# A change to a kernel

A Trainium2 kernel in raw Bass. Each change is traced through the code before it is run; then its result is given, and at the end why.

## The inputs

From the reference program:

~~~python
kernel_name = 'mk_macaron_d2_jaxref_r8_5c5668'
~~~

The reference program's inputs, by name, type and shape:

~~~text
L0_attn_x: float32 [4, 512, 128]
L0_attn_W_q: float32 [1024, 128]
L0_attn_W_k: float32 [1024, 128]
L0_attn_W_v: float32 [1024, 128]
L0_attn_W_o: float32 [128, 1024]
L0_ffn_Wg: float32 [128, 8]
L0_ffn_bg: float32 [8]
L0_ffn_W1: float32 [8, 128, 512]
L0_ffn_b1: float32 [8, 512]
L0_ffn_W2: float32 [8, 512, 128]
L0_ffn_b2: float32 [8, 128]
L1_attn_W_Q: float32 [128, 128]
L1_attn_W_K: float32 [128, 128]
L1_attn_W_V: float32 [128, 128]
L1_attn_W_K_prime: float32 [128, 128]
L1_attn_W_O: float32 [128, 128]
L1_attn_alpha: float32 []
L1_ffn_Wqkv: float32 [6, 128, 3072]
L1_ffn_q_scale: float32 [6, 64]
L1_ffn_k_scale: float32 [6, 64]
L1_ffn_Wo: float32 [6, 1024, 128]
L1_ffn_ln_g: float32 [6, 128]
L1_ffn_ln_b: float32 [6, 128]
L1_ffn_W1: float32 [6, 128, 682]
L1_ffn_b1: float32 [6, 682]
L1_ffn_W2: float32 [6, 341, 128]
L1_ffn_b2: float32 [6, 128]
~~~

## The kernel

This version passes the check below. Parts that the changes do not touch are left out, as marked.

~~~python
from contextlib import ExitStack
import numpy as np
import concourse.bass as bass
from concourse import mybir
ALU = mybir.AluOpType
ACT = mybir.ActivationFunctionType
AX_X = mybir.AxisListType.X
F32 = mybir.dt.float32
BF16 = mybir.dt.bfloat16
P = 128
D = 128
SEQS, T = 4, 512
TILES = T // P
NTOK = SEQS * T
LN_EPS = 1e-5
EXPERTS, HID = 8, 512
HBLK = HID // P
LIN_HEADS, LIN_DK = 16, 64
DEPTH, HEADS, DH, WINDOW = 6, 16, 64, 32
INNER = HEADS * DH
# ... lines 21 to 23 left out
FF = int(D * 4 * 2 / 3)
FBLK = -(-FF // P)
# ... lines 26 to 58 left out
    def sem(name):
        used.append(nc.alloc_semaphore(f"{stage}_{name}"))
        return used[-1]
    return sem
def layernorm_block(nc, M, src, dst, name, shifted=None, full=None):
    WIDE = 32
    with ExitStack() as ctx:
        sem = stage_semaphores(nc, ctx, name)
        sb = lambda n, s: ctx.enter_context(nc.sbuf_tensor(f"{name}_{n}", s, F32))
        mean_full, centred, squared, var_full, step, rstd_full, out_ready, opened = (
            sem(n) for n in ("mean_full", "centred", "squared", "var_full", "step", "rstd_full", "out_ready", "opened"))
        sq = sb("sq", [P, SEQS, T])
        var, rstd, tmp = (sb(n, [P, SEQS * TILES]) for n in ("var", "rstd", "tmp"))
# ... lines 72 to 96 left out
        if full is not None:
# ... lines 98 to 104 left out
            def _(pool):
                pool.wait_ge(M.full_loaded, 16 * M.full_dmas)
                pool.tensor_scalar(M.f_other[:, :], M.sel[:, SUM_ROW:SUM_ROW + 1], -1.0, 1.0, ALU.mult, ALU.add).then_inc(M.f_folded, 1)
                pool.tensor_scalar(M.f_coefs[:, 1:2], M.alpha[:, :], -1.0, 1.0, ALU.mult, ALU.add).then_inc(M.f_folded, 1)
# ... lines 109 to 113 left out
                pool.tensor_tensor(M.f_coefs[:, :], M.f_coefs[:, :], M.f_other[:, :].broadcast_to([P, 2]), ALU.mult).then_inc(M.f_folded, 1)
                pool.wait_ge(M.f_folded, 4)
                pool.tensor_tensor(M.f_coefs[:, :], M.f_coefs[:, :], M.sel[:, SUM_ROW:SUM_ROW + 1].broadcast_to([P, 2]),
                                   ALU.add).then_inc(M.f_prepared, 1)
# ... lines 118 to 125 left out
        def _(act):
            for s in range(SEQS):
                act.wait_ge(centred, s + 1)
                act.activation(sq[:, s, :], dst[:, seq(s)], ACT.Square).then_inc(squared, 1)
        @block.vector
        def _(dve):
            for s in range(SEQS):
                dve.wait_ge(mean_full, s + 1)
                dve.tensor_tensor(dst[:, seq(s)], src[:, seq(s)], MEAN[s], ALU.subtract).then_inc(centred, 1)
            dve.wait_ge(var_full, 1)
# ... lines 136 to 147 left out
def expert_block(nc, M, W, name, layers):
# ... lines 149 to 153 left out
    with ExitStack() as ctx:
        sem = stage_semaphores(nc, ctx, name)
        sb = lambda n, s, d=F32: ctx.enter_context(nc.sbuf_tensor(f"{name}_{n}", s, d))
# ... lines 157 to 168 left out
        halves = sb("halves", [P, 2, 2, INNER])
# ... lines 170 to 178 left out
        spread = sb("spread", [P, 2, NTOK])
# ... lines 180 to 256 left out
        def _(act):
# ... lines 258 to 269 left out
            for s in range(SEQS):
                act.wait_ge(logits_full, s + 1)
                act.activation(prob[:, seq(s)], ACC[s][0:EXPERTS, :], ACT.Sigmoid, bias=M.bg[:, :]).then_inc(prob_ready, 1)
            for i in range(UNITS):
# ... lines 274 to 277 left out
                act.activation(hid[:, i % HELD, :], HB[i % 4], ACT.Relu,
                               bias=M.b1[:, e * HBLK + k:e * HBLK + k + 1]).then_inc(relu_done, 1)
# ... lines 280 to 282 left out
        def _(pool):
            def rest_of_tokens(s):
                pool.wait_ge(x_cut, s + 1)
                pool.tensor_tensor(x_lo[:, seq(s)], M.xh[:, seq(s)], x_bits[:, seq(s)], ALU.subtract).then_inc(x_split, 1)
            def rest_of_weights(e):
# ... lines 288 to 290 left out
                pool.tensor_tensor(w_lo[:, e % 2, :], w1[:, e % 2, :], w_bits[:, :], ALU.subtract).then_inc(w_split, 1)
# ... lines 292 to 294 left out
            def rest_of_chunk(c):
                pool.wait_ge(chunk_cut, c + 1)
                pool.tensor_tensor(halves[:, c % 2, 1, :], raw[:, c % 2, :], halves[:, c % 2, 0, :],
                                   ALU.subtract).then_inc(chunk_split, 1)
            def store_chunk(c):
                L, k = CHUNKS[c]
                pool.wait_ge(chunk_split, c + 1)
                pool.dma_start(M.parted[L, :, k, :, :], halves[:, c % 2, :, :]).then_inc(chunk_stored[c % 2], 16)
# ... lines 303 to 319 left out
        def _(dve):
# ... lines 321 to 359 left out
            for s in range(SEQS):
                dve.wait_ge(second_done, UNITS - (SEQS - 1 - s) * HBLK)
                dve.scalar_tensor_tensor(out=M.x[:, seq(s)], in0=ACC[s], scalar=0.5, in1=M.x[:, seq(s)],
                                         op0=ALU.mult, op1=ALU.add).then_inc(x_updated, 1)
def linear_attention_block(nc, M):
    with ExitStack() as ctx:
        sem = stage_semaphores(nc, ctx, "lin")
        sb = lambda n, s, d=F32: ctx.enter_context(nc.sbuf_tensor(f"lin_{n}", s, d))
# ... lines 368 to 382 left out
        def _(pe):
# ... lines 384 to 398 left out
            for s in range(SEQS):
                pe.wait_ge(copied_qk, s + 1)
                for i in range(TILES):
                    mm = pe.transpose(B[s][:, i * P:(i + 1) * P], M.xh[:, (s * TILES + i) * P:(s * TILES + i + 1) * P],
                                      M.ident[:, :])
# ... lines 404 to 440 left out
        def _(dve):
# ... lines 442 to 452 left out
            for s in range(SEQS):
                dve.wait_ge(out_full, s + 1)
                dve.tensor_tensor(M.x[:, s * T:(s + 1) * T], M.x[:, s * T:(s + 1) * T], B[s][:, :],
                                  ALU.add).then_inc(x_updated, 1)
def local_transformer_block(nc, M, W, name):
# ... lines 458 to 460 left out
    with ExitStack() as ctx:
        sem = stage_semaphores(nc, ctx, name)
        sb = lambda n, s, d=F32: ctx.enter_context(nc.sbuf_tensor(f"{name}_{n}", s, d))
# ... lines 464 to 466 left out
        qT_ready, kT_ready, outT_ready, q_squared, k_squared, exp_done, v_ready, pt_ready = (
            sem(n) for n in ("qT_ready", "kT_ready", "outT_ready", "q_squared", "k_squared", "exp_done", "v_ready",
                             "pt_ready"))
        q_rotated, z_attn, max_ready, e_ready, k_rotated, p_summed, recip_ready, p_ready = (
            sem(n) for n in ("q_rotated", "z_attn", "max_ready", "e_ready", "k_rotated", "p_summed", "recip_ready", "p_ready"))
        q_added, q_ready, k_added, k_ready = (
            sem(n) for n in ("q_added", "q_ready", "k_added", "k_ready"))
# ... lines 474 to 485 stand in the diff
        gate_bias_loaded, lin_bias_loaded, norm_loaded = (
            sem(n) for n in ("gate_bias_loaded", "lin_bias_loaded", "norm_loaded"))
# ... lines 488 to 490 left out
        pe_passed, pool_passed, sp_passed = (sem(n) for n in ("pe_passed", "pool_passed", "sp_passed"))
        zs = M.zs
# ... lines 493 to 497 left out
        w2 = sb("w2", [P, FBLK * D])
        vec = sb("vec", [P, 2 * FBLK + 3])
# ... lines 500 to 509 left out
        V2 = sb("V2", [P, KEPT, TILES, T])
        negmax, total, recip = (sb(n, [P, HEADS]) for n in ("negmax", "total", "recip"))
# ... lines 512 to 519 stand in the diff
        def weights(L, k):
            return w_hl[:, (3 * L + PLACE[k]) % SLOTS, :, :]
        pair = lambda b: M.psum[:, b:b + 2, :].rearrange("p a n -> p (a n)")
        WB, XB, YB, FB, ZB = 0, 2, 4, 6, 7
# ... lines 524 to 527 left out
        spread_heads = lambda a, n: a.rearrange("p (c q o) -> p c q o", c=2, o=1).broadcast_to([P, 2, PAIRS, n])
        def upto(L, t, m=1):
            return L * (TS * m) + (t + 1 + CREDIT) * m
        def upto_seq(L, s, m=1):
            return L * (SEQS * m) + (s + 1 + CREDIT) * m
# ... lines 533 to 535 left out
        def lasts(t):
            return t % TILES == TILES - 1
        @block.sync
        def _(sp):
            def load_scales(L):
                sp.dma_start(scales[:, :, :],
                             W["scales"][ds(L, 1), :].broadcast_to([P, 4 * DH]).rearrange("p (a d) -> p a d", d=DH)
# ... lines 543 to 550 left out
            def load_vec(L, a, b, loaded):
                sp.dma_start(vec[:, a:b], W["vec"][ds(L, 1), :, a:b].rearrange("o p n -> p (o n)")).then_inc(loaded, 16)
            def load_values(L, t):
                i, b = t % TILES, (L * TS + t) % KEPT
                sp.wait_ge(v_ready, upto(L, t))
# ... lines 556 to 562 left out
            def refill(L, n):
                if n == 2:
                    sp.wait_ge(y_full, upto(L, -1))
                    sp.sem_inc(sp_passed, 1)
                    load_wo(L)
                if n == 5:
                    sp.wait_ge(xn_ready, upto_seq(L, -1))
                    sp.sem_inc(sp_passed, 1)
                    load_vec(L, 2 * FBLK + 1, 2 * FBLK + 3, norm_loaded)
                if n == 7:
                    sp.wait_ge(gelu_done, upto_seq(L, -1, FBLK))
                    sp.sem_inc(sp_passed, 1)
                    load_vec(L, FBLK + 1, 2 * FBLK + 1, gate_bias_loaded)
                if n == 8:
                    sp.wait_ge(lin_full, upto_seq(L, -1, FBLK))
                    sp.sem_inc(sp_passed, 1)
                    load_w1(L)
                    sp.wait_ge(ffn_full, upto_seq(L, -1))
                    sp.sem_inc(sp_passed, 1)
                    load_w2(L)
                    sp.wait_ge(z_ffn, upto_seq(L, -1))
                    sp.sem_inc(sp_passed, 1)
                    load_vec(L, 0, FBLK + 1, lin_bias_loaded)
            def step(L, n, live, later):
# ... lines 587 to 589 left out
                if n == 1 and live(n):
                    sp.wait_ge(tables_ready, L * 4 + 4)
                    sp.sem_inc(sp_passed, 1)
# ... lines 593 to 595 left out
            load_vec(0, 2 * FBLK + 1, 2 * FBLK + 3, norm_loaded)
            load_vec(0, FBLK + 1, 2 * FBLK + 1, gate_bias_loaded)
            load_w1(0)
            load_w2(0)
            load_vec(0, 0, FBLK + 1, lin_bias_loaded)
# ... lines 601 to 611 left out
        def _(pe):
# ... lines 613 to 626 left out
            def project_k(L, t, full):
# ... lines 628 to 632 left out
                if full:
                    pe.wait_ge(pt_ready, upto(L, t - 3))
                else:
                    pe.wait_ge(k_rotated, upto(L, t - 1))
                    pe.wait_ge(kT_ready, upto(L, t - 2))
                project(XB, L, t, 1, k_full)
            def project_v(L, t, full):
# ... lines 640 to 643 left out
                else:
                    pe.wait_ge(v_ready, upto(L, t - 1))
                project(YB, L, t, 2, v_full)
            def project_q(L, t, full):
                if t == 0:
                    pe.wait_ge(wq_loaded, L * 32 + 32)
                if full:
                    pe.wait_ge(outT_ready, upto(L, t - 3))
# ... lines 652 to 654 left out
            def turn_k(L, t, follows):
# ... lines 656 to 658 left out
                else:
                    pe.wait_ge(pt_ready, upto(L, t - 2))
                turn(XB, qk_k, tk_full)
            def turn_q(L, t, follows):
                pe.wait_ge(q_ready, upto(L, t))
                if follows:
                    pe.wait_ge(v_ready, upto(L, t + 1))
# ... lines 666 to 668 left out
            def scores(L, t):
                i = t % TILES
                pe.wait_ge(qT_ready, upto(L, t))
                for c in range(2):
                    pe.matmul(M.bank[YB + c], M.ident16[:, :],
                              M.mask[:, int(i > 0), :].rearrange("p (o k) -> p o k", o=1).broadcast_to([P, PAIRS, 2 * WINDOW]),
                              start=True, stop=False, skip_group_check=True)
                pe.wait_ge(kT_ready, upto(L, t))
                pe.sem_inc(pe_passed, 1)
# ... lines 678 to 684 left out
            def turn_probs(L, t, follows):
                pe.wait_ge(p_ready, upto(L, t))
                if follows:
                    pe.wait_ge(kT_ready, upto(L, t + 1))
                else:
                    pe.wait_ge(pt_ready, upto(L, t - 1))
                turn(XB, prob, pt_full)
            def values(L, t, follows):
# ... lines 693 to 695 left out
                else:
                    pe.wait_ge(outT_ready, upto(L, t - 1))
                pe.wait_ge(v2_loaded[i], v2_count(L, t))
                pe.wait_ge(pt_ready, upto(L, t))
                pe.sem_inc(pe_passed, 1)
# ... lines 701 to 709 left out
            def output(L, t):
                i, s = t % TILES, t // TILES
                if t == 0:
# ... lines 713 to 749 stand in the diff
                    if t == TILES - 1:
                        pe.wait_ge(w1_loaded, L * 16 + 16)
                    pe.wait_ge(xn_ready, upto_seq(L, s))
                else:
                    pe.wait_ge(gelu_done, upto_seq(L, s, FBLK) - (FBLK - k))
                pe.matmul(M.bank[FB][0:blk(k), :], w1[:, FF + k * P:FF + k * P + blk(k)], xn[:, :],
                          start=True, stop=True).then_inc(gate_full, 1)
            def lin(L, t, k, newest):
                s = t // TILES
                if k == 0:
                    pe.wait_ge(z_attn, upto(L, newest))
                elif k == 1:
                    pe.wait_ge(hid_ready, upto_seq(L, s, FBLK) - 2)
                    pe.wait_ge(z_attn, upto(L, newest))
                else:
                    pe.wait_ge(gelu_done, upto_seq(L, s, FBLK))
                bank = FB if k == 2 else ZB
                pe.matmul(M.bank[bank][0:blk(k), :], w1[:, k * P:k * P + blk(k)], xn[:, :],
                          start=True, stop=True).then_inc(lin_full, 1)
# ... lines 769 to 776 stand in the diff
                                   start=(k == 0), stop=(k == FBLK - 1))
                mm.then_inc(ffn_full, 1)
            def step(L, n, live):
                newest = n - 4 if live(n - 4) else -1
                if live(n):
                    project_k(L, n, live(n - 3))
                if live(n - 4):
# ... lines 784 to 798 stand in the diff
                    turn_k(L, n - 1, live(n))
                    turn_q(L, n - 1, live(n))
                if live(n - 7) and lasts(n - 7):
                    lin(L, n - 7, 0, newest)
                if live(n - 6) and lasts(n - 6):
                    gate(L, n - 6, 0)
# ... lines 805 to 815 stand in the diff
                    scores(L, n - 1)
            pe.wait_ge(cleared, 3)
            for n in range(TS):
                step(0, n, lambda t: t >= 0)
            for L in range(1, DEPTH):
                for n in range(TS):
                    step(L, n, lambda t: True)
            for n in range(9):
# ... lines 824 to 830 stand in the diff
                act.wait_ge(z_cut, L * SEQS + s + 1)
                if L * SEQS + s >= 2:
                    act.wait_ge(q_full, upto(L, (s - 1) * TILES - 1))
                act.activation(z_hi[:, s % 2, :], z_bits[:, :], ACT.Copy).then_inc(z_high, 1)
            def square_q(L, t):
                act.wait_ge(q_full, upto(L, t))
                act.wait_ge(k_totalled, upto(L, t))
                act.activation(sq[:, :], W_, ACT.Square).then_inc(q_squared, 1)
            def square_k(L, t):
                act.wait_ge(k_full, upto(L, t))
                act.wait_ge(q_totalled, upto(L, t - 1))
                act.activation(sq[:, :], X_, ACT.Square).then_inc(k_squared, 1)
            def copy_v(L, t):
# ... lines 844 to 847 left out
                act.activation(V[:, (L * TS + t) % KEPT, :, :].rearrange("p c n -> p (c n)"), Y_, ACT.Copy).then_inc(v_ready, 1)
            def copy_q(L, t):
                act.wait_ge(tq_full, upto(L, t))
                act.activation(qT[:, :, :].rearrange("p q n -> p (q n)"), Y_, ACT.Copy).then_inc(qT_ready, 1)
            def copy_k(L, t):
                i = t % TILES
                act.wait_ge(tk_full, upto(L, t))
                act.activation(kT[:, :, WINDOW + i * P:WINDOW + (i + 1) * P], X_.rearrange("p (q n) -> p q n", n=P),
                               ACT.Copy).then_inc(kT_ready, 1)
            def copy_out(L, t):
                act.wait_ge(pv_full, upto(L, t))
                act.activation(outT[:, :, :, :].rearrange("p c m n -> p (c m n)"), W_, ACT.Copy).then_inc(outT_ready, 1)
            def exponential(L, t):
                act.wait_ge(e_ready, upto(L, t))
                flat = prob[:, :, :, :].rearrange("p q c k -> p (q c k)")
                act.activation(flat, flat, ACT.Exp).then_inc(exp_done, 1)
# ... lines 864 to 877 stand in the diff
                    act.wait_ge(gate_bias_loaded, L * 16 + 16)
                act.wait_ge(gate_full, upto_seq(L, t // TILES, FBLK) - (FBLK - 1 - k))
                act.activation(gg[0:blk(k), k, :], M.bank[FB][0:blk(k), :], ACT.Gelu,
                               bias=vec[0:blk(k), FBLK + 1 + k:FBLK + 2 + k]).then_inc(gelu_done, 1)
# ... lines 882 to 889 stand in the diff
                    square_k(L, n)
                if live(n - 2):
                    exponential(L, n - 2)
                if live(n - 3):
                    copy_out(L, n - 3)
                if live(n - 7) and lasts(n - 7):
# ... lines 896 to 901 stand in the diff
                if live(n - 6) and lasts(n - 6):
                    affine(L, n - 6)
                if live(n - 1):
# ... lines 905 to 916 left out
            for n in range(9):
                step(DEPTH, n, lambda t: t < 0)
# ... lines 919 to 925 stand in the diff
            def load_part(L, k, h, loaded):
                pool.dma_start(weights(L, k)[:, h, :], M.parted[L, :, k, h, :]).then_inc(loaded, 16)
# ... lines 928 to 937 left out
            def root(L, t):
                step = L * (TS * 9) + t * 9
                pool.wait_ge(guess_ready, upto(L, t))
# ... lines 941 to 944 left out
                pool.sem_inc(pool_passed, 1)
                pool.tensor_scalar(ru[:, :], rt[:, :], 0.375, -1.25, ALU.mult, ALU.add).then_inc(root_step, 1)
# ... lines 947 to 949 left out
                pool.sem_inc(pool_passed, 1)
                pool.tensor_scalar(ru[:, :], ru[:, :], 1.875, None, ALU.add).then_inc(root_step, 1)
# ... lines 952 to 958 left out
                pool.sem_inc(pool_passed, 1)
                pool.tensor_scalar(rt[:, :], rt[:, :], -0.5, 1.5, ALU.mult, ALU.add).then_inc(root_step, 1)
                pool.wait_ge(root_step, step + 9)
                pool.tensor_tensor(rn[:, :], rn[:, :], rt[:, :], ALU.mult).then_inc(root_ready, 1)
            def total_of(L, t, rotated, rc, rs, added):
                pool.wait_ge(rotated, upto(L, t))
                pool.tensor_tensor(rc, rc, rs[:, :], ALU.add).then_inc(added, 1)
# ... lines 966 to 971 left out
            def rest_of_tokens(L, s):
# ... lines 973 to 975 left out
                pool.tensor_tensor(z_lo[:, s % 2, :], zs[:, s, 0:T], z_bits[:, :], ALU.subtract).then_inc(z_split, 1)
# ... lines 977 to 980 left out
            def factors(L, first):
                if first == 2:
                    pool.wait_ge(scales_loaded, L * 16 + 16)
                for a in range(first, first + 2):
                    pool.tensor_tensor(rot[:, a, :, :], M.tables[:, a, :, :],
                                       scales[:, a, :].rearrange("p (o d) -> p o d", o=1).broadcast_to([P, TILES, DH]),
# ... lines 987 to 1004 stand in the diff
                if n in (3, 5) and L + 1 < DEPTH:
                    pool.wait_ge(k_full, upto(L, -1))
# ... lines 1007 to 1029 left out
                if live(n - 5) and lasts(n - 5):
# ... lines 1031 to 1036 left out
                    step(L, n, lambda t: True)
            for n in range(5):
                step(DEPTH, n, lambda t: t < 0)
# ... lines 1040 to 1046 stand in the diff
                dve.wait_ge(scales_loaded, 16)
                for a in (2, 3, 0, 1):
                    dve.tensor_tensor(rot[:, a, :, :], M.tables[:, a, :, :],
                                      scales[:, a, :].rearrange("p (o d) -> p o d", o=1).broadcast_to([P, TILES, DH]),
                                      ALU.mult).then_inc(tables_ready, 1)
            def cut_tokens(L, s):
                dve.wait_ge(z_ffn, upto_seq(L, s - SEQS))
# ... lines 1054 to 1056 left out
                dve.tensor_scalar(z_bits[:, :].bitcast(I32), zs[:, s, 0:T].bitcast(I32), LOW_BITS, None,
                                  ALU.bitwise_and).then_inc(z_cut, 1)
            def by_cosine(L, t, c, squared, bank, rc, ready, before):
                dve.wait_ge(squared, upto(L, t))
                dve.wait_ge(ready, upto(L, t - before))
                dve.tensor_tensor(heads(rc), heads(bank),
                                  rot[:, c, t % TILES, :].rearrange("p (o d) -> p o d", o=1).broadcast_to([P, HEADS, DH]),
                                  ALU.mult)
            def total_squares(L, t, a, totalled):
                dve.tensor_reduce(ssq[:, a:a + HEADS], heads(sq[:, :]), AX_X, ALU.add).then_inc(totalled, 1)
            def floored(L, t):
                dve.wait_ge(k_totalled, upto(L, t))
                dve.wait_ge(q_totalled, upto(L, t))
                dve.tensor_scalar(ssq[:, :], ssq[:, :], 1e-24, None, ALU.max).then_inc(floor_ready, 1)
            def guess(L, t):
                dve.wait_ge(floor_ready, upto(L, t))
                dve.tensor_scalar(rn[:, :].bitcast(I32), ssq[:, :].bitcast(I32), -0.5, float(0x5F3759DF), ALU.mult,
                                  ALU.add).then_inc(guess_ready, 1)
            def by_sine(L, t, c, bank, rs, rotated):
                dve.tensor_tensor(
                    rs[:, :].rearrange("p (h a d) -> p h a d", a=2, d=DH // 2),
                    bank.rearrange("p (h a d) -> p h a d", a=2, d=DH // 2)[:, :, ::-1, :],
                    rot[:, c, t % TILES, :].rearrange("p (o a d) -> p o a d", o=1, a=2).broadcast_to([P, HEADS, 2, DH // 2]),
# ... lines 1080 to 1084 left out
            def subtract(L, t):
                dve.wait_ge(max_ready, upto(L, t))
                dve.tensor_tensor(pair_major(prob[:, :, :, :]), by_pair(Y_), spread_heads(negmax[:, :], 2 * WINDOW),
                                  ALU.add).then_inc(e_ready, 1)
            def sum_probs(L, t):
                dve.wait_ge(exp_done, upto(L, t))
                dve.tensor_reduce(total[:, :].rearrange("p (c q) -> p c q", c=2), pair_major(prob[:, :, :, :]), AX_X,
                                  ALU.add).then_inc(p_summed, 1)
# ... lines 1093 to 1095 left out
            def add_attention(L, t):
                s, i = t // TILES % SEQS, t % TILES
                dve.wait_ge(y_full, upto(L, t))
                dve.tensor_tensor(zs[0:64, s, i * P:(i + 1) * P], zs[0:64, s, i * P:(i + 1) * P],
# ... lines 1100 to 1115 stand in the diff
                dve.wait_ge(lin_full, upto_seq(L, t // TILES, FBLK) - (FBLK - 1 - k))
                bank = FB if k == 2 else ZB
                dve.scalar_tensor_tensor(out=gg[0:blk(k), k, :], in0=M.bank[bank][0:blk(k), :], scalar=vec[0:blk(k), k:k + 1],
                                         in1=gg[0:blk(k), k, :], op0=ALU.add, op1=ALU.mult).then_inc(hid_ready, 1)
            def add_ffn(L, t):
                s = t // TILES
                r = s % SEQS
                dve.wait_ge(ffn_full, upto_seq(L, s))
                dve.scalar_tensor_tensor(out=zs[0:64, r, 0:T], in0=M.bank[ZB][0:64, :],
                                         scalar=vec[0:64, FBLK:FBLK + 1], in1=zs[0:64, r, 0:T],
                                         op0=ALU.add, op1=ALU.add)
                dve.scalar_tensor_tensor(out=zs[64:P, r, 1:T + 1], in0=M.bank[ZB][64:P, :],
                                         scalar=vec[64:P, FBLK:FBLK + 1], in1=zs[64:P, r, 1:T + 1],
                                         op0=ALU.add, op1=ALU.add).then_inc(z_ffn, 1)
                if L * SEQS + s >= (DEPTH - 1) * SEQS:
                    x_out = M.x[:, r * T:(r + 1) * T]
                    dve.wait_ge(z_ffn, upto_seq(L, s))
                    dve.scalar_tensor_tensor(out=x_out[0:64], in0=zs[0:64, r, 0:T], scalar=0.5, in1=x_out[0:64],
                                             op0=ALU.mult, op1=ALU.add)
                    dve.scalar_tensor_tensor(out=x_out[64:P], in0=zs[64:P, r, 1:T + 1], scalar=0.5, in1=x_out[64:P],
                                             op0=ALU.mult, op1=ALU.add).then_inc(x_added, 1)
            def step(L, n, live):
                if live(n):
# ... lines 1139 to 1142 left out
                    by_cosine(L, n, 2, k_squared, X_, rc_k[:, n % 2, :], k_ready, 2)
# ... lines 1144 to 1147 left out
                        dve.wait_ge(k_added, L * TS + n)
                    by_sine(L, n, 3, X_, rs_k, k_rotated)
                if live(n - 9) and lasts(n - 9):
# ... lines 1151 to 1163 stand in the diff
                    if n == 0:
                        dve.wait_ge(tables_ready, L * 4 + 4)
                    by_cosine(L, n, 0, q_squared, W_, rc_q[:, :], q_ready, 1)
# ... lines 1167 to 1174 stand in the diff
                if live(n - 9) and lasts(n - 9):
                    add_ffn(L, n - 9)
                if live(n):
                    by_sine(L, n, 1, W_, rs_q, q_rotated)
                if live(n - 1):
                    maximum(L, n - 1)
                    subtract(L, n - 1)
# ... lines 1182 to 1193 left out
def full_tensors(nc, ctx, M):
    sb = lambda n, s: ctx.enter_context(nc.sbuf_tensor(f"full_{n}", s, F32))
    sem = lambda n: ctx.enter_context(nc.semaphore(f"early_{n}"))
    M.f_coefs, M.f_other = sb("coefs", [P, 2]), sb("other", [P, 1])
    M.f_wqkk = sb("wqkk", [P, 3, 4 * P])
    M.f_wv, M.f_wo = sb("wv", [P, D]), sb("wo", [P, 4 * D])
    M.f_lowest = sb("lowest", [P, 2, TILES, P])
    M.f_V = sb("V", [P, 2, TILES, AH, 32])
    M.f_loaded, M.f_prepared, M.f_folded = (sem(n) for n in ("loaded", "prepared", "folded"))
def full_attention_block(nc, M):
# ... lines 1204 to 1208 left out
    SETS, KEPT = 4, 4
    HI, SELECTED, SIGNS = 3 * AD, 0, 2
    with ExitStack() as ctx:
        sem = stage_semaphores(nc, ctx, "full")
        sb = lambda n, s, d=F32: ctx.enter_context(nc.sbuf_tensor(f"full_{n}", s, d))
# ... lines 1214 to 1239 left out
        def value_step(K):
            u, k = at(K, VALUES)
            return (u, k // 8, k % 8 // 2) if u is not None and k % 2 == 0 else (None, None, None)
        a_nth, b_nth = {}, {}
        for K in range(FIRST, LAST + 1):
            u, k = at(K, 0)
            if u is not None:
                a_nth["max", u, k] = len(a_nth)
            for name, offset in (("turn", TURN), ("sums", SUMS), ("back", BACK), ("out", OUT)):
                if begins(K, offset) is not None:
                    a_nth[name, begins(K, offset)] = len(a_nth)
            u, k = at(K, LATER)
            if u is not None:
# ... lines 1253 to 1351 left out
        def _(act):
            for K in range(FIRST, LAST + 1):
                u, j = at(K, LATER)
                if u is not None:
                    for e in range(2):
                        y, kb, r = j // 8, j % 8 // 2, 2 * (1 - j % 2) + e
                        n, done = b_nth["exp", u, j, e], values_count(u, y, kb) - SETS
                        if done > 0 and j % 2 == 0 and e == 0:
                            act.wait_ge(values_done, done)
# ... lines 1361 to 1368 left out
                for y in range(3):
                    u = begins(K, PROJECT + 2 * y)
                    if u is not None:
# ... lines 1372 to 1378 left out
                        else:
                            act.activation(plain[:, m % 2, :], B[B_BANKS[n % 3]], ACT.Identity,
                                           bias=M.sel[:, SELECTED + y - 1:SELECTED + y]).then_inc(b_free, 1)
                u, y, kb = value_step(K - 1)
                if u is not None and kb == TILES - 1:
# ... lines 1384 to 1386 left out
                    act.activation(raw[:, y, :], B[PV], ACT.Identity, scale=coefs[:, y:y + 1]).then_inc(values_out, 1)
        @block.gpsimd
        def _(pool):
            for K in range(FIRST, LAST + 1):
                for y in range(3):
                    u = begins(K, PROJECT + 2 * y)
                    if u:
# ... lines 1394 to 1400 left out
                        pool.tensor_tensor(qkk[:, u % KEPT, y, :], high[:, m % 2, :], rest[:, m % 2, :],
                                           ALU.add).then_inc(split_ready, 1)
# ... lines 1403 to 1409 left out
                if u is not None:
                    pool.wait_ge(a_free, a_nth["back", u] + 1)
                    pool.tensor_tensor(mixed[:, :], part[:, 0, :], part[:, 1, :], ALU.add).then_inc(mixed_ready, 1)
        @block.vector
        def _(dve):
            for K in range(FIRST, LAST + 1):
# ... lines 1416 to 1422 left out
                for y in range(3):
                    u = begins(K, PROJECT + 2 * y + 1)
                    if u is not None:
# ... lines 1426 to 1431 left out
                        if u == 0:
# ... lines 1433 to 1437 left out
                            dve.tensor_tensor(qkk[:, u % KEPT, y, :], high[:, m % 2, :], rest[:, m % 2, :],
                                              ALU.add).then_inc(split_ready, 1)
                u = begins(K, CUT)
                if u is not None:
# ... lines 1442 to 1448 left out
                    dve.tensor_tensor(bottom, least[:, u % 2, :, :, :], top, ALU.subtract).then_inc(low_ready, 1)
                u = begins(K, TURN)
                if u is not None:
                    n = a_nth["turn", u]
                    dve.wait_ge(a_full, n + 1)
                    dve.tensor_tensor(shifted[:, u % 2, :], qkk[:, u % KEPT, 0, :], B[A_PAIRS[n % 2][0]], ALU.add).then_inc(a_free, 1)
# ... lines 1455 to 1470 left out
                if u is not None:
                    n, s = a_nth["out", u], u // 4
                    dve.wait_ge(a_full, n + 1)
                    dve.tensor_tensor(M.x[:, s * T:(s + 1) * T], M.x[:, s * T:(s + 1) * T], B[A_PAIRS[n % 2][0]],
                                      ALU.add).then_inc(a_free, 1)
def program(nc, A, out):
    M = Shared()
    with ExitStack() as ctx:
        sb = lambda n, s, d=F32: ctx.enter_context(nc.sbuf_tensor(n, s, d))
        sem = lambda n: ctx.enter_context(nc.semaphore(n))
        M.psum = ctx.enter_context(nc.psum_tensor("psum", [P, 8, 512], F32))
        M.bank = [M.psum[:, b, :] for b in range(8)]
        M.x = sb("x", [P, NTOK])
        M.zs = sb("zs", [P, SEQS, T + 2])
        M.ident = sb("ident", [P, P])
        M.ident16 = sb("ident16", [P, P], BF16)
        M.mean_w = sb("mean_w", [P, P])
        M.tables = sb("tables", [P, 4, TILES, DH])
        mask32 = sb("mask32", [P, 2, 2 * WINDOW])
        M.mask = sb("mask", [P, 2, 2 * WINDOW], BF16)
        M.sel = sb("sel", [P, 5])
        M.alpha = sb("alpha", [P, 1])
        M.parted = nc.dram_tensor("parted", (DEPTH, P, 3, 2, INNER), F32).ap()
        x_loaded, const_loaded, consts = sem("x_loaded"), sem("const_loaded"), sem("consts")
        M.moe_loaded, M.lin_loaded, M.full_loaded, stored = (
            sem("moe_loaded"), sem("lin_loaded"), sem("full_loaded"), sem("stored"))
        early = ctx.enter_context(ExitStack())
        M.xh = early.enter_context(nc.sbuf_tensor("xh_early", [P, NTOK], F32))
        with ExitStack() as moe:
# ... lines 1500 to 1509 left out
            with nc.Block() as block:
                @block.sync
                def _(sp):
                    for s in range(SEQS):
                        sp.dma_start(M.x[:, s * T:(s + 1) * T], A["xT"][:, s * T:(s + 1) * T]).then_inc(x_loaded, 16)
                    sp.dma_start(M.ident[:, :], A["ident"]).then_inc(const_loaded, 16)
# ... lines 1516 to 1522 left out
                    sp.dma_start(M.alpha[:, :], A["alpha"].broadcast_to([P, 1])).then_inc(M.full_loaded, 16)
                    sp.wait_ge(x_loaded, 16 * SEQS)
                @block.vector
                def _(dve):
                    dve.memset(M.mean_w[:, :], 1.0 / D).then_inc(consts, 1)
                    dve.wait_ge(const_loaded, 48)
                    dve.tensor_copy(M.ident16[:, :], M.ident[:, :]).then_inc(consts, 1)
# ... lines 1530 to 1554 left out
def rotary_constants():
# ... lines 1556 to 1562 left out
    scale = np.power(base[None, :], power[:, None]).astype(f)
# ... lines 1564 to 1583 left out
    I = {k: np.asarray(v) for k, v in I.items()}
# ... lines 1585 to 1631 left out
~~~

## The check

Each version is built for the chip and then run in the instruction-level simulator with its race detector on. The run must end, and the outputs must be finite and agree with the reference within bounds. A version can fail by a data race, a semaphore race, a deadlock, NaN or inf, wrong values, a read of memory that it has not written, or a refusal by the build. The simulator fills memory that was never written with NaN and refuses most reads of bytes that still belong to an earlier tile.

## Change 1, to the kernel above

~~~diff
--- before.py
+++ after.py
@@ -474,12 +474,12 @@
         q_totalled, k_totalled, floor_ready, guess_ready, root_step = (
             sem(n) for n in ("q_totalled", "k_totalled", "floor_ready", "guess_ready", "root_step"))
         root_ready = sem("root_ready")
-        mean_full, var_full, spread_full, gate_full, lin_full, ffn_full = (
-            sem(n) for n in ("mean_full", "var_full", "spread_full", "gate_full", "lin_full", "ffn_full"))
-        xc_squared, xn_ready, gelu_done = (sem(n) for n in ("xc_squared", "xn_ready", "gelu_done"))
-        centred, var_ready, xn_scaled, hid_ready, z_ffn = (
-            sem(n) for n in ("centred", "var_ready", "xn_scaled", "hid_ready", "z_ffn"))
-        rstd_step, rstd_ready = sem("rstd_step"), sem("rstd_ready")
+        rows_full, back_full, gate_full, lin_full, ffn_full = (
+            sem(n) for n in ("rows_full", "back_full", "gate_full", "lin_full", "ffn_full"))
+        rows_normed, xn_ready, gelu_done = (sem(n) for n in ("rows_normed", "xn_ready", "gelu_done"))
+        row_stats, stats_ready, hid_ready, z_ffn = (
+            sem(n) for n in ("row_stats", "stats_ready", "hid_ready", "z_ffn"))
+        rstd_step, norm_ready = sem("rstd_step"), sem("norm_ready")
         v2_loaded = [sem(f"v2_loaded_{i}") for i in range(TILES)]
         wq_loaded, wk_loaded, wv_loaded, wo_loaded, w1_loaded, w2_loaded, scales_loaded = (
             sem(n) for n in ("wq_loaded", "wk_loaded", "wv_loaded", "wo_loaded", "w1_loaded", "w2_loaded", "scales_loaded"))
@@ -512,8 +512,9 @@
         prob = sb("prob", [P, PAIRS, 2, 2 * WINDOW])
         PT = sb("PT", [P, PAIRS, P])
         outT = sb("outT", [P, 2, PAIRS // 2, P])
-        xc, sqf, xn = sb("xc", [P, T]), sb("sqf", [P, T]), sb("xn", [P, T])
-        var, rstd, vt = (sb(n, [P, TILES]) for n in ("var", "rstd", "vt"))
+        rows, xn = sb("rows", [P, TILES, D]), sb("xn", [P, T])
+        halves, stats = sb("halves", [P, TILES, 6]), sb("stats", [P, TILES, 2])
+        var, rstd, vt, lift = (sb(n, [P, TILES]) for n in ("var", "rstd", "vt", "lift"))
         gg = sb("gg", [P, FBLK, T])
         block = ctx.enter_context(nc.Block())
         SLOTS, PLACE = 6, {1: 0, 2: 1, 0: 2}
@@ -713,37 +714,32 @@
                     pe.wait_ge(wo_loaded, L * 16 + 16)
                 pe.wait_ge(outT_ready, upto(L, t))
                 if i == 0:
-                    pe.wait_ge(centred, upto_seq(L, s - 1))
+                    pe.wait_ge(hid_ready, upto_seq(L, s - 2, FBLK) - 1)
                 elif i == 1:
-                    pe.wait_ge(var_ready, upto_seq(L, s - 1))
                     pe.wait_ge(z_ffn, upto_seq(L, s - 2))
                 elif i == 2:
-                    pe.wait_ge(z_attn, upto(L, t - 1))
+                    pe.wait_ge(xn_ready, upto_seq(L, s - 1))
                 else:
                     pe.wait_ge(hid_ready, upto_seq(L, s - 1, FBLK) - 2)
+                pe.wait_ge(z_attn, upto(L, t - 1))
+                pe.sem_inc(pe_passed, 1)
                 for p in range(PAIRS):
                     mm = pe.matmul(M.bank[ZB][:, 0:P], wo[:, p, :], outT[:, p // (PAIRS // 2), p % (PAIRS // 2), :],
                                    start=(p == 0), stop=(p == PAIRS - 1))
                 mm.then_inc(y_full, 1)
-            def mean(L, t):
+            def turn_rows(L, t):
+                s = t // TILES
                 pe.wait_ge(z_attn, upto(L, t))
-                pe.wait_ge(hid_ready, upto_seq(L, t // TILES - 1, FBLK) - 1)
-                pe.matmul(M.bank[ZB], M.mean_w[:, :], zs[:, t // TILES % SEQS, 0:T], start=True, stop=True).then_inc(mean_full, 1)
-            def variance(L, t, newest):
-                pe.wait_ge(xc_squared, upto_seq(L, t // TILES))
+                pe.wait_ge(hid_ready, upto_seq(L, s - 1, FBLK))
+                for i in range(TILES):
+                    mm = pe.transpose(M.bank[FB][:, i * P:(i + 1) * P], zs[:, s % SEQS, i * P:(i + 1) * P], M.ident[:, :])
+                mm.then_inc(rows_full, 1)
+            def turn_back(L, t, newest):
+                pe.wait_ge(rows_normed, upto_seq(L, t // TILES))
                 pe.wait_ge(z_attn, upto(L, newest))
                 for i in range(TILES):
-                    mm = pe.matmul(M.bank[ZB][:, i * P:(i + 1) * P], sqf[:, i * P:(i + 1) * P], M.mean_w[:, :],
-                                   start=True, stop=True)
-                mm.then_inc(var_full, 1)
-            def spread(L, t):
-                s = t // TILES
-                pe.wait_ge(rstd_ready, upto_seq(L, s))
-                pe.wait_ge(hid_ready, upto_seq(L, s - 1, FBLK))
-                for i in range(TILES):
-                    mm = pe.matmul(M.bank[FB][:, i * P:(i + 1) * P], rstd[:, i:i + 1].broadcast_to([P, P]), M.ident[:, :],
-                                   start=True, stop=True)
-                mm.then_inc(spread_full, 1)
+                    mm = pe.transpose(M.bank[ZB][:, i * P:(i + 1) * P], rows[:, i, :], M.ident[:, :])
+                mm.then_inc(back_full, 1)
             def gate(L, t, k):
                 s = t // TILES
                 if k == 0:
@@ -769,8 +765,7 @@
             def last_matmul(L, t, newest):
                 if t == TILES - 1:
                     pe.wait_ge(w2_loaded, L * 16 + 16)
-                if newest is not None:
-                    pe.wait_ge(var_ready, upto_seq(L, newest // TILES))
+                pe.wait_ge(z_attn, upto(L, newest))
                 pe.wait_ge(hid_ready, upto_seq(L, t // TILES, FBLK))
                 for k in range(FBLK):
                     mm = pe.matmul(M.bank[ZB], w2[0:blk(k), k * D:(k + 1) * D], gg[0:blk(k), k, :],
@@ -784,15 +779,15 @@
                     output(L, n - 4)
                 if live(n - 3):
                     values(L, n - 3, live(n - 1))
-                if live(n - 6) and lasts(n - 6):
-                    spread(L, n - 6)
+                if live(n - 5) and lasts(n - 5):
+                    turn_rows(L, n - 5)
                 if live(n - 7) and lasts(n - 7):
                     gate(L, n - 7, 1)
                 if live(n):
                     project_v(L, n, live(n - 2))
                     project_q(L, n, live(n - 3))
-                if live(n - 5) and lasts(n - 5):
-                    variance(L, n - 5, newest)
+                if live(n - 6) and lasts(n - 6):
+                    turn_back(L, n - 6, newest)
                 if live(n - 8) and lasts(n - 8):
                     lin(L, n - 8, 1, newest)
                 if live(n - 1):
@@ -805,11 +800,9 @@
                 if live(n - 8) and lasts(n - 8):
                     lin(L, n - 8, 2, newest)
                 if live(n - 9) and lasts(n - 9):
-                    last_matmul(L, n - 9, n - 5 if live(n - 5) else None)
+                    last_matmul(L, n - 9, newest)
                 if live(n - 7) and lasts(n - 7):
                     gate(L, n - 7, 2)
-                if live(n - 4) and lasts(n - 4):
-                    mean(L, n - 4)
                 if live(n - 2):
                     turn_probs(L, n - 2, live(n - 1))
                 if live(n - 1):
@@ -824,7 +817,7 @@
                 step(DEPTH, n, lambda t: t < 0)
         @block.scalar
         def _(act):
-            for one in (qT_ready, kT_ready, q_squared, k_squared, exp_done, v_ready, pt_ready, outT_ready, xc_squared, xn_ready):
+            for one in (qT_ready, kT_ready, q_squared, k_squared, exp_done, v_ready, pt_ready, outT_ready, rows_normed, xn_ready):
                 act.sem_inc(one, CREDIT)
             act.sem_inc(gelu_done, CREDIT * FBLK)
             def round_tokens(L, s):
@@ -864,14 +857,17 @@
             def copy_probs(L, t):
                 act.wait_ge(pt_full, upto(L, t))
                 act.activation(PT[:, :, :].rearrange("p q n -> p (q n)"), X_, ACT.Copy).then_inc(pt_ready, 1)
-            def square_centred(L, t):
-                act.wait_ge(centred, upto_seq(L, t // TILES))
-                act.activation(sqf[:, :], xc[:, :], ACT.Square).then_inc(xc_squared, 1)
+            def norm_rows(L, t):
+                act.wait_ge(norm_ready, upto_seq(L, t // TILES))
+                for i in range(TILES):
+                    done = act.activation(rows[:, i, :], M.bank[FB][:, i * P:(i + 1) * P], ACT.Identity,
+                                          scale=rstd[:, i:i + 1], bias=lift[:, i:i + 1])
+                done.then_inc(rows_normed, 1)
             def affine(L, t):
                 if t == TILES - 1:
                     act.wait_ge(norm_loaded, L * 16 + 16)
-                act.wait_ge(xn_scaled, upto_seq(L, t // TILES))
-                act.activation(xn[:, :], xn[:, :], ACT.Identity, scale=vec[:, 2 * FBLK + 1:2 * FBLK + 2],
+                act.wait_ge(back_full, upto_seq(L, t // TILES))
+                act.activation(xn[:, :], M.bank[ZB], ACT.Identity, scale=vec[:, 2 * FBLK + 1:2 * FBLK + 2],
                                bias=vec[:, 2 * FBLK + 2:2 * FBLK + 3]).then_inc(xn_ready, 1)
             def gelu(L, t, k):
                 if k == 0 and t == TILES - 1:
@@ -882,8 +878,6 @@
             def step(L, n, live):
                 if live(n - 3):
                     copy_probs(L, n - 3)
-                if live(n - 5) and lasts(n - 5):
-                    square_centred(L, n - 5)
                 if live(n - 7) and lasts(n - 7):
                     gelu(L, n - 7, 0)
                 if live(n):
@@ -896,6 +890,8 @@
                     gelu(L, n - 7, 1)
                 if live(n - 8) and lasts(n - 8):
                     gelu(L, n - 8, 2)
+                if live(n - 6) and lasts(n - 6):
+                    norm_rows(L, n - 6)
                 if live(n):
                     copy_v(L, n)
                     square_q(L, n)
@@ -919,7 +915,7 @@
         @block.gpsimd
         def _(pool):
             for one in (tq_full, tk_full, q_full, k_full, v_full, y_full, s_full, pt_full, pv_full, q_ready, k_ready,
-                        mean_full, var_full, spread_full, ffn_full, rstd_ready):
+                        rows_full, back_full, ffn_full, norm_ready):
                 pool.sem_inc(one, CREDIT)
             pool.sem_inc(gate_full, CREDIT * FBLK)
             pool.sem_inc(lin_full, CREDIT * FBLK)
@@ -987,18 +983,24 @@
                                        ALU.mult).then_inc(tables_ready, 1)
             def deviation(L, t):
                 s = t // TILES
-                step = L * (SEQS * 4) + s * 4
-                pool.wait_ge(var_ready, upto_seq(L, s))
+                step = L * (SEQS * 7) + s * 7
+                pool.wait_ge(stats_ready, upto_seq(L, s))
+                pool.tensor_scalar(var[:, :], stats[:, :, 1], LN_EPS, None, ALU.add).then_inc(rstd_step, 1)
+                pool.tensor_scalar(lift[:, :], stats[:, :, 0], -1.0, None, ALU.mult).then_inc(rstd_step, 1)
+                pool.wait_ge(rstd_step, step + 2)
+                pool.sem_inc(pool_passed, 1)
                 pool.tensor_tensor(rstd[:, :], var[:, :], minus_half[:, 0:TILES], ALU.pow).then_inc(rstd_step, 1)
-                pool.wait_ge(rstd_step, step + 1)
+                pool.wait_ge(rstd_step, step + 3)
                 pool.tensor_tensor(vt[:, :], rstd[:, :], rstd[:, :], ALU.mult).then_inc(rstd_step, 1)
-                pool.wait_ge(rstd_step, step + 2)
+                pool.wait_ge(rstd_step, step + 4)
                 pool.tensor_tensor(vt[:, :], vt[:, :], var[:, :], ALU.mult).then_inc(rstd_step, 1)
-                pool.wait_ge(rstd_step, step + 3)
+                pool.wait_ge(rstd_step, step + 5)
                 pool.sem_inc(pool_passed, 1)
                 pool.tensor_scalar(vt[:, :], vt[:, :], -0.5, 1.5, ALU.mult, ALU.add).then_inc(rstd_step, 1)
-                pool.wait_ge(rstd_step, step + 4)
-                pool.tensor_tensor(rstd[:, :], rstd[:, :], vt[:, :], ALU.mult).then_inc(rstd_ready, 1)
+                pool.wait_ge(rstd_step, step + 6)
+                pool.tensor_tensor(rstd[:, :], rstd[:, :], vt[:, :], ALU.mult).then_inc(rstd_step, 1)
+                pool.wait_ge(rstd_step, step + 7)
+                pool.tensor_tensor(lift[:, :], lift[:, :], rstd[:, :], ALU.mult).then_inc(norm_ready, 1)
             def step(L, n, live):
                 if live(n - 1):
                     root(L, n - 1)
@@ -1040,7 +1042,7 @@
         @block.vector
         def _(dve):
             for one in (q_rotated, z_attn, max_ready, e_ready, k_rotated, p_summed, recip_ready, p_ready, q_totalled, k_totalled,
-                        floor_ready, guess_ready, centred, var_ready, xn_scaled, z_ffn):
+                        floor_ready, guess_ready, stats_ready, z_ffn):
                 dve.sem_inc(one, CREDIT)
             dve.sem_inc(hid_ready, CREDIT * FBLK)
             def factors():
@@ -1100,16 +1102,15 @@
                                   M.bank[ZB][0:64, 0:P], ALU.add)
                 dve.tensor_tensor(zs[64:P, s, i * P + 1:(i + 1) * P + 1], zs[64:P, s, i * P + 1:(i + 1) * P + 1],
                                   M.bank[ZB][64:P, 0:P], ALU.add).then_inc(z_attn, 1)
-            def centre(L, t):
+            def row_statistics(L, t):
                 s = t // TILES
-                dve.wait_ge(mean_full, upto_seq(L, s))
-                dve.tensor_tensor(xc[:, :], zs[:, s % SEQS, 0:T], M.bank[ZB], ALU.subtract).then_inc(centred, 1)
-            def take_variance(L, t):
-                dve.wait_ge(var_full, upto_seq(L, t // TILES))
-                dve.tensor_scalar(var[:, :], M.bank[ZB].rearrange("p (i n) -> p i n", n=P)[:, :, 0], LN_EPS, None, ALU.add).then_inc(var_ready, 1)
-            def rescale(L, t):
-                dve.wait_ge(spread_full, upto_seq(L, t // TILES))
-                dve.tensor_tensor(xn[:, :], xc[:, :], M.bank[FB], ALU.mult).then_inc(xn_scaled, 1)
+                dve.wait_ge(rows_full, upto_seq(L, s))
+                for i in range(TILES):
+                    dve.bn_stats(halves[:, i, :], M.bank[FB][:, i * P:(i + 1) * P]).then_inc(row_stats, 1)
+                for i in range(TILES):
+                    dve.wait_ge(row_stats, (L * SEQS + s) * TILES + i + 1)
+                    mv = dve.bn_aggr(stats[:, i, :], halves[:, i, :])
+                mv.then_inc(stats_ready, 1)
             def hidden(L, t, k):
                 if k == 0 and t == TILES - 1:
                     dve.wait_ge(lin_bias_loaded, L * 16 + 16)
@@ -1151,13 +1152,11 @@
                     hidden(L, n - 9, 2)
                 if live(n - 4):
                     add_attention(L, n - 4)
-                if live(n - 6) and lasts(n - 6):
-                    rescale(L, n - 6)
                 if live(n - 2):
                     sum_probs(L, n - 2)
                     invert(L, n - 2)
                 if live(n - 5) and lasts(n - 5):
-                    take_variance(L, n - 5)
+                    row_statistics(L, n - 5)
                 if live(n - 8) and lasts(n - 8):
                     hidden(L, n - 8, 1)
                 if live(n):
@@ -1167,8 +1166,6 @@
                     total_squares(L, n, 0, q_totalled)
                 if live(n - 7) and lasts(n - 7):
                     hidden(L, n - 7, 0)
-                if live(n - 4) and lasts(n - 4):
-                    centre(L, n - 4)
                 if live(n):
                     floored(L, n)
                     guess(L, n)
~~~

### Trace

1. Hunks in order.
 - Semaphores: rows_full, back_full, rows_normed, row_stats, stats_ready and norm_ready replace the mean, variance and spread set.
 - SBUF: xc and sqf go. rows [P,4,128], halves [P,4,6], stats [P,4,2] and lift [P,4] come.
 - PE: output's waits change on bank ZB (7); turn_rows writes FB (6); turn_back writes ZB; last_matmul waits z_attn(newest).
 - PE step order: turn_rows at n-5, turn_back at n-6; mean, variance and spread removed.
 - ACT: norm_rows reads FB at n-6; affine reads ZB.
 - Pool: credits change; deviation takes 7 root_step-like increments on rstd_step per sequence.
 - DVE: row_statistics at n-5 replaces centre, take_variance and rescale (n-4, n-5, n-6).

2. Legality and space. `dve.bn_stats(halves[:, i, :], M.bank[FB][...])` reads 128 fp32 from PSUM on VectorE, and gives 6 values; bn_aggr gives mean and variance in 2. Pool reads stats, var and lift, all SBUF. ACT reads PSUM with [P,1] scale and bias. PE transposes fp32 into fp32 PSUM, 4 × 128 columns = one bank. Two [P,512] tensors leave and one comes with a few small ones, so space shrinks.

3. Arithmetic. After the turn, partitions are tokens. `lift` becomes -mean, then -mean*rstd, and norm_rows gives x*rstd - mean*rstd. Turning back restores feature partitions, and affine applies the per-feature scale and bias. The columns 0:T of zs are those that mean used. Values agree.

4. Counts. row_stats has no credit: sequence s of layer L waits (L*4+s)*4+i+1. L=0,s=0 waits 1..4; L=2,s=1 waits 37..40; the tail with L=DEPTH=6,s=-1 waits 93..96, which is 24 sequences times 4. rstd_step: 2 first, then 3, 4, 5, 6, 7, so 7 per sequence, base L*28+s*7. The final `lift` multiply increments norm_ready. The credited names cover every upto_seq wait on the new semaphores. The counts close.

5. FB reuse. FF=341, FBLK=3. Does turn_rows overwrite something unread? It waits hid_ready for all three blocks of s-1; hidden 2 follows lin 2, which itself waited for all gelus. Then bn_stats to stats_ready to norm_ready orders DVE before ACT on FB. gate 0 waits xn_ready, which follows back_full, which follows rows_normed. FB is closed in every phase.

6. SBUF reuse. rows, stats, lift and rstd for s+1 are rewritten only after rows_full(s+1), which waits hid_ready(s); that follows gate, xn_ready, back_full, rows_normed and norm_ready of s. Closed by that chain.

7. Deadlock, steady state. With n=4m: turn_rows waits hidden 2, which DVE issues early in the same step from lin 2 of step n-1. With n=4m+1: output i=1, then turn_back waiting norm_rows, which ACT reaches after copy_out(n-3), fed by values earlier in that PE step. Pool's deviation is in step n-1. No wait points forward, so no cycle appears.

8. ZB in steady state, n=4m+1. ZB was last used by last_matmul (sequence m-3, step 4m) and read by add_ffn. Output at step 4m+1 has t=4m-3, i=1, s=m-1 and runs `pe.wait_ge(z_ffn, upto_seq(L, s - 2))`, that is sequence m-3. turn_back follows it on PE and waits z_attn(newest), so it is protected. Output i=2 waits xn_ready(s-1), protecting affine's read; i=3 waits hidden 0; i=0 waits hidden 1 of s-2. All of these close, but the z_ffn wait lives inside output only.

9. ZB in the tail: does that protection still exist when output is not live? The tail is step(DEPTH, n, t<0) for n=0..8.
 - n=4: output would need n-4=0<0, so it is dead. turn_rows(-1) runs, then last_matmul(-5), sequence -2, writes ZB.
 - n=5: output(1) is dead. turn_back(-1) runs and writes ZB. Its waits are `rows_normed` for sequence -1 and `z_attn` up to newest. newest is -1 because live(1) is false, so z_attn refers to add_attention(-1) at n=3.
Neither names z_ffn of sequence -2.

10. Is add_ffn(-5) before turn_back by another path? rows_normed(-1) comes from norm_rows (ACT n=5), after norm_ready (pool deviation n=4), after stats_ready(-1), from row_statistics on DVE at n=4. In the DVE step the order is `row_statistics(L, n - 5)`, later `add_ffn(L, n - 9)`. Thus the signal leaves DVE before add_ffn is issued, and cannot cover it. PE order gives last_matmul before turn_back, but add_ffn depends on last_matmul and returns nothing to PE before n=5. The printed pool and ACT work on this chain (deviation, norm_rows) waits on no z_ffn; cut_tokens is not live. SP's z_ffn wait at n==8 gates a load that turn_back does not await.

11. Did the earlier form have this link? The removed rescale ran on DVE at n=5, after add_ffn at n=4, and its xn_scaled fed xn_ready and thus the next ZB writer, lin 0 at n=6. The removal took that ordering away, while turn_back now also writes ZB one step earlier. So turn_back's write to bank 7 and add_ffn's reads of `M.bank[ZB][0:64, :]` and `[64:P, :]` are unordered. The Trainium skill's PSUM page says that a TensorE write and a VectorE access to the same bank and quadrant must be kept apart by semaphore, as the hardware does not arbitrate.

12. Weighing. Counts, shapes, FB and steady-state ZB hold. The tail of the last layer leaves one WAR on ZB with nothing to order it. Timing may usually let add_ffn finish, since the pool chain and ACT stand between, so values might survive, but the race detector judges order rather than luck. The forecast is a data race on PSUM bank 7 at the drain of the pipeline.

Verdict before the run: it fails with a data race (chance of passing: 10 in 100).

### Result

The version failed with a data race.

~~~text
PsumBankConflict: PSUM bank conflict (core 0): PE WRITE(psum) and the earlier DVE READ(psum) both use PSUM bank 7, partitions 0-31, and nothing orders them: the earlier instruction is DVE instruction #2095 and engine PE is only synchronized with DVE instructions through #2094.
Prior Instruction I-35228 : DVE TensorScalarPtr wait:S[loc0_ffn_full]>=27 out=[dt.float32@zs_set+1028:[[2056, 64], [1, 512]]] in=[dt.float32@psum_set+3584:[[4096, 64], [1, 512]], dt.float32@loc0_vec_set+3:[[9, 64], [1, 1]], dt.float32@zs_set+1028:[[2056, 64], [1, 512]]] op0=AluOpType.add reverse0=False op1=AluOpType.add reverse1=False apply_transpose=False is_tensor_scalar_addr=False is_scalar_tensor_tensor=True is_tensor_tensor_scan=False negate_second_output=False 
Current Instruction I-25490 :  PE Matmult wait:S[loc0_z_attn]>=100 out=[dt.float32@psum_set+3584:[[4096, 128], [1, 128]]] in=[dt.float32@ident_set:[[128, 128], [1, 128]], dt.float32@loc0_rows_set:[[512, 128], [1, 128]]] start_tensor_calc=True stop_tensor_calc=True is_transpose=True tile_size=(128, 128) tile_position=(0, 0) 
~~~

## Trying a fix

Steps 9 to 11 found this fault. PE's transpose waiting `z_attn` >= 100 is `turn_back` of sequence -1 (96 + 4). DVE #2095, waiting `ffn_full` >= 27 (24 - 1 + 4), is `add_ffn` of sequence -2. `turn_back` itself needs `z_ffn` of s - 1, since `output` is dead there.

~~~diff
--- before.py
+++ after.py
@@ -737,4 +737,5 @@
             def turn_back(L, t, newest):
                 pe.wait_ge(rows_normed, upto_seq(L, t // TILES))
+                pe.wait_ge(z_ffn, upto_seq(L, t // TILES - 1))
                 pe.wait_ge(z_attn, upto(L, newest))
                 for i in range(TILES):
~~~

The added wait asks for 27 in the failing step, which only the second half of `add_ffn` for sequence -2 supplies. Its `last_matmul` stands one PE step earlier, so no cycle arises; for sequence 0 the credit of 4 suffices. In steady state `output` already waits for the same count. `z_ffn` is raised by DVE alone, first by its credit and after that only on the compute instructions of `add_ffn`, so its counts stay ordered. The later tail writes of ZB follow `xn_ready` or `hid_ready`. A fault hidden in the last steps remains possible but unlikely. Chance of passing: 92 in 100.

The patched version passed the check.

The run confirms the order on bank 7 in the drain, and that no other failure follows under this check; the patched version was not run on a chip. The patch cures the fault. Both halves of `add_ffn` read the bank, so waiting for the second adds no needless order.

## Why change 1 failed

The rule that decides the case is the message's, and the Trainium skill's PSUM page agrees: a TensorE write and a VectorE read of one bank and quadrant at once are not arbitrated, raise an error and mostly give the reader wrong data. A chip is exposed if the two overlap.

Before the change, `rescale` protected the read by `add_ffn` in the drain: DVE ran it after `add_ffn`, and PE's next write of ZB waited on its result through `xn_ready`.

The trace in hindsight. Steps 9 and 10 decided the case and hold: the guarding wait sits in a stage that is dead at n = 5, and `stats_ready` leaves DVE too early to cover the read. Step 11 holds too for the earlier form.

The place of `deviation` in steps 7 and 10, and the absence of another pool wait, rest on left-out lines; the message settles that nothing there ordered the pair. The pass of the patched version bears out steps 3 and 4 on values and counts under the check. Step 12's doubt about timing on a chip stays open.

To carry over. When a change to a software pipeline adds or moves a PSUM writer, or removes a stage whose signal carried an order, check each drain step for bank reuse whose only protecting wait sits in a stage that is no longer live, and check whether a signal leaves its engine before the read it should cover.
